# A change to a kernel

A Trainium2 kernel in raw Bass. Each change is traced through the code before it is run; then its result is given, and at the end why.

## The inputs

From the reference program:

~~~python
kernel_name = 'mk_macaron_d1_jaxref_r4_02c34a'
~~~

The reference program's inputs, by name, type and shape:

~~~text
L0_attn_x: float32 [8, 512, 256]
L0_attn_Wq: float32 [256, 256]
L0_attn_Wk: float32 [256, 256]
L0_attn_Wv: float32 [256, 256]
L0_attn_Wb: float32 [256, 4]
L0_attn_qc_w: float32 [256, 4]
L0_attn_kc_w: float32 [256, 4]
L0_attn_vc_w: float32 [256, 4]
L0_attn_fir_s: float32 [4, 64, 3]
L0_attn_fir_l: float32 [4, 64, 31]
L0_attn_gW1: float32 [1280, 128]
L0_attn_gb1: float32 [128]
L0_attn_gW2: float32 [128, 4]
L0_attn_gb2: float32 [4]
L0_attn_temp: float32 [4]
L0_attn_eps_floor: float32 [4, 4]
L0_attn_onorm_w: float32 [64]
L0_attn_Wo: float32 [256, 256]
L0_ffn_w1: float32 [256, 1024]
L0_ffn_b1: float32 [1024]
L0_ffn_w2: float32 [1024, 256]
L0_ffn_b2: float32 [256]
~~~

## The kernel

This version passes the check below. Parts that the changes do not touch are left out, as marked.

~~~python
from contextlib import ExitStack
import concourse.bass as bass
from concourse import mybir
F32 = mybir.dt.float32
F32R = mybir.dt.float32r
ALU = mybir.AluOpType
ACT = mybir.ActivationFunctionType
AX = mybir.AxisListType
SEQS, T, C = 8, 512, 256
P = 128
TILES = T // P
HALVES = C // P
HEADS, D = 4, 64
HID = 1024
KT = HID // P
CHUNK = 32
CPT = P // CHUNK
UNITS = TILES * HEADS
BR = 4
CONV = 4
GROUPS = C // 32
LONG, SHORT = 31, 3
TAPG = 8
PAD = 4 * (TAPG - 1)
WIDE = 32 + T
RING = 2
def macaron_kernel(nc, x, Wq, Wk, Wv, Wb, qc_w, kc_w, vc_w, fir_s, fir_l, gW1, gb1, gW2, gb2,
                   temp, eps_floor, onorm_w, Wo, w1, b1, w2, b2, out):
    ctx = ExitStack()
    with ctx:
        def sb(name, shape, dt=F32):
            return ctx.enter_context(nc.sbuf_tensor(name, shape, dt))
        def sem(name):
            return ctx.enter_context(nc.semaphore(name))
# ... lines 35 to 41 left out
        eye32 = sb("eye32", [P, CHUNK])
        w1_hi, w1_lo = sb("w1_hi", [P, HALVES, HID], F32R), sb("w1_lo", [P, HALVES, HID], F32R)
        w2_hi, w2_lo = sb("w2_hi", [P, KT, C], F32R), sb("w2_lo", [P, KT, C], F32R)
        wqkv_hi, wqkv_lo = sb("wqkv_hi", [P, 3, HALVES, C], F32R), sb("wqkv_lo", [P, 3, HALVES, C], F32R)
# ... lines 46 to 51 left out
        conv_col = sb("conv_col", [P, 3, HALVES, CONV])
        fir_w = sb("fir_w", [P, GROUPS, TAPG + 1, 32])
# ... lines 54 to 64 left out
        wqkv_st = flat[:, 4096:5632].rearrange("p (w k n) -> p w k n", w=3, k=HALVES)
# ... lines 66 to 91 left out
        v_shift = sb("v_shift", [P, GROUPS, WIDE])
# ... lines 93 to 126 left out
        taps_l = f_fm[:, 0, 0:GROUPS * (LONG + 1)].rearrange("p (g n) -> p g n", g=GROUPS)
        taps_s = f_fm[:, 1, 0:GROUPS * CONV].rearrange("p (g n) -> p g n", g=GROUPS)
# ... lines 129 to 157 left out
        back = [MERGE, RECUR, STATS, STAT, LOGIT, MIX, FFN_C]
        both = [MERGE, RECUR, FFN_A, STATS, LN2, V, STAT, K, LOGIT, FIR, Q, MIX, V_T, FFN_C, L_OFF]
# ... lines 160 to 164 left out
        KQV = (2, 0, 1)
# ... lines 166 to 189 left out
        def claim(pe, at, what, k=0):
# ... lines 191 to 193 left out
        def where(at, what, k=0):
            b, _, _ = content(at, what, k)
            return BANKS[b], filled[b]
        def arrive(eng, at, what, k=0):
            b, _, fills = content(at, what, k)
            eng.wait_ge(filled[b], fills)
            return BANKS[b], emptied[b]
        def copied(eng, at, what, k=0):
            b, uses, _ = content(at, what, k)
            eng.wait_ge(emptied[b], uses + 1)
        ffn_loaded = sem("ffn_loaded")
        w_loaded = sem("w_loaded")
        c_loaded = sem("c_loaded")
        const_made = sem("const_made")
        setup_dve = sem("setup_dve")
        x_loaded = sem("x_loaded")
        y_stored = sem("y_stored")
        bias1_added = sem("bias1_added")
        x2_begun = sem("x2_begun")
        bias2_added = sem("bias2_added")
        var_made = [sem(f"var_made{n}") for n in range(3)]
        std_made = [sem(f"std_made{n}") for n in range(3)]
        xn_made = [sem(f"xn_made{n}") for n in range(3)]
        next_ready = sem("next_ready")
        xhi_made = [sem(f"xhi_made{n}") for n in range(4)]
        gelu_made = [sem(f"gelu_made{n}") for n in range(2)]
        h_split = [sem(f"h_split{n}") for n in range(2)]
        h_used = [sem(f"h_used{n}") for n in range(2)]
        x1_made = sem("x1_made")
        y_made = sem("y_made")
        tap_made = sem("tap_made")
        conv_made = sem("conv_made")
        silu_made = sem("silu_made")
        v_stored = sem("v_stored")
        v_shifted = sem("v_shifted")
        kq_squared = sem("kq_squared")
        rows_made = sem("rows_made")
        nrm_made = sem("nrm_made")
        qnrm_made = sem("qnrm_made")
        qroot_made = sem("qroot_made")
        kqroot_made = sem("kqroot_made")
        l_made = sem("l_made")
# ... lines 236 to 241 stand in the diff
        ks_ready = sem("ks_ready")
        rhs_made = sem("rhs_made")
        du_ready = sem("du_ready")
        du_made = sem("du_made")
        s_ready = sem("s_ready")
        s_made = sem("s_made")
        dl_made = sem("dl_made")
        stat_squared = sem("stat_squared")
        stat_used = sem("stat_used")
        max_made = sem("max_made")
        stat_made = sem("stat_made")
        half_stats = sem("half_stats")
        pre_made = sem("pre_made")
        hm_made = sem("hm_made")
        lshift_made = sem("lshift_made")
        exp_made = sem("exp_made")
        mix_made = sem("mix_made")
        mix_squared = sem("mix_squared")
        onrm_made = sem("onrm_made")
        oroot_made = sem("oroot_made")
        norm_made = sem("norm_made")
        passed = sem("passed")
        dve_step = sem("dve_step")
# ... lines 265 to 273 stand in the diff
            one_pass(Pass("head"))
            for i in range(SEQS - 2):
                one_pass(Pass("body", i))
            one_pass(Pass("last", SEQS - 2))
            one_pass(Pass("tail", SEQS - 1))
        block = ctx.enter_context(nc.Block())
        @block.sync
        def _(sp):
            sp.sem_inc(y_stored, 1)
            loads = 0
            def load(dst, src, **kw):
                nonlocal loads
                loads += 1
                sp.dma_start(dst, src, **kw).then_inc(c_loaded, 16)
            def load_x(n):
                src = x_v[n:n + 1] if isinstance(n, int) else x_v[bass.ds(n, 1)]
                sp.dma_start(x_in[:, :, :], src.rearrange("a p t c -> (a p) t c")).then_inc(x_loaded, 16)
            load_x(0)
            sp.dma_start(w1_st, w1.rearrange("(k p) n -> p k n", p=P)).then_inc(ffn_loaded, 16)
            sp.dma_start(b1_col[:, :], b1.rearrange("(k p) -> p k", p=P), allow_slow_non_contiguous=True).then_inc(ffn_loaded, 16)
            sp.dma_start(w2_st, w2.rearrange("(k p) n -> p k n", p=P)).then_inc(ffn_loaded, 16)
            sp.dma_start(b2_st, b2.partition_broadcast(P)).then_inc(ffn_loaded, 16)
            for n, w in enumerate((Wk, Wq, Wv)):
                sp.dma_start(wqkv_st[:, n], w.rearrange("(k p) n -> p k n", p=P)).then_inc(w_loaded, 16)
            sp.dma_start(wh_st, gW1[0:C, :].rearrange("(k p) n -> p k n", p=P)).then_inc(w_loaded, 16)
            sp.dma_start(wo_st, Wo.rearrange("(k p) n -> p k n", p=P)).then_inc(w_loaded, 16)
            sp.wait_ge(const_made, ZEROED)
            load(gb1_col[:, :], gb1.rearrange("(p a) -> p a", a=1))
            for n, w in enumerate((kc_w, qc_w, vc_w)):
                load(conv_col[:, n], w.rearrange("(h p) j -> p h j", p=P))
            for s in range(CONV):
                rows = slice(32 * s, 32 * s + 32)
                load(taps_l[rows, :, 1:LONG + 1], fir_l.rearrange("h d j -> (h d) j").rearrange("(g c) j -> c g j", c=32))
                load(taps_s[rows, :, 1:SHORT + 1], fir_s.rearrange("h d j -> (h d) j").rearrange("(g c) j -> c g j", c=32))
            rows = gW1[C:C + 3 * BR * D, :].rearrange("(s d) n -> d s n", d=D)
            load(stat_rows[0], rows[:, 0:8, :])
            load(stat_rows[1][:, 0:BR, :], rows[:, 8:, :])
            br_rows = gW1[C + 3 * BR * D:, :].rearrange("(s d) n -> s d n", d=D)
            for n, pair in enumerate(((0, 1), (1, 0), (2, 3))):
                for half, b in enumerate(pair):
# ... lines 314 to 330 left out
            assert loads == C_LOADED, ("C_LOADED", loads)
            sp.wait_ge(const_made, CONST_MADE)
            def one_pass(at):
                if at.front:
# ... lines 335 to 341 left out
                    for s in range(CONV):
# ... lines 343 to 370 left out
        @block.gpsimd
        def _(pool):
            made = 0
            def make(ins):
                nonlocal made
                made += 1
                ins.then_inc(const_made, 1)
                pool.wait_ge(const_made, made)
            for t, v in ((taps_l, 0.0), (taps_s, 0.0), (wb_pad[:, :, :], 0.0), (w2g_pad[:, :, :], 0.0),
                         (gb2_col[:, :], 0.0)):
                make(pool.memset(t, v))
            assert made == ZEROED
            make(pool.memset(ident[:, :], 0.0))
            make(pool.affine_select(out=ident[:, :], in_=ident[:, :], compare_op=ALU.not_equal, fill=1.0, base=0,
                                    pattern=[[-1, P]], channel_multiplier=1))
            assert made == IDENT_MADE
            for t, v in ((low_strict[:, :], 1.0), (up_incl[:, :], 1.0), (eye32[:, :], 0.0), (x_t[:, :, :], 0.0),
                         (stat_sel, 0.0), (mean_sel, 0.0), (head_mask, 0.0), (v_shift[:, :, :], 0.0),
                         (ms_tok[:, :, :], 0.0), (mx_tok[:, :, :], 0.0)):
                make(pool.memset(t, v))
            for c in range(CPT):
                rows = slice(32 * c, 32 * c + 32)
                make(pool.affine_select(out=low_strict[rows, :], in_=low_strict[rows, :], compare_op=ALU.is_gt, fill=0.0,
                                        base=0, pattern=[[-1, CHUNK]], channel_multiplier=1))
                make(pool.affine_select(out=eye32[rows, :], in_=eye32[rows, :], compare_op=ALU.not_equal, fill=1.0,
                                        base=0, pattern=[[-1, CHUNK]], channel_multiplier=1))
            make(pool.affine_select(out=up_incl[:, :], in_=up_incl[:, :], compare_op=ALU.is_ge, fill=0.0,
                                    base=0, pattern=[[1, P]], channel_multiplier=-1))
            for half in range(2):
                part = slice(D * half, D * half + D)
                make(pool.memset(mean_sel[:, half, part], 1.0 / D))
            for par in range(2):
                for st in range(2):
                    for slot in range(BR):
                        rows = stat_sel[:, BR * (2 * par + st) + slot, D * st:D * st + D].rearrange("d (g m) -> d g m", g=2)
                        make(pool.memset(rows[:, :, 0:BR * HEADS].rearrange("d g (h s) -> d g h s", s=BR)[:, :, :, slot:slot + 1],
                                         1.0))
            for n in range(4):
                for slot in range(BR):
                    make(pool.affine_select(out=head_mask, in_=head_mask, compare_op=ALU.not_equal, fill=1.0,
# ... lines 411 to 416 stand in the diff
                    pool.wait_ge(x1_made, 2 * at.i + 2)
                    pool.sem_inc(passed, 1)
                    pool.tensor_copy(x2_tok[:, :, :], x1_tok[:, :, :]).then_inc(x2_begun, 1)
                    pool.wait_ge(x2_begun, at.i + 1)
                if at.front:
                    j = at.j
                    pool.wait_ge(x_loaded, 16 * j + 16)
                    pool.wait_ge(xn_made[0], j + 1)
                    for t in range(TILES):
# ... lines 426 to 431 stand in the diff
                        below = CHUNK - 1 - k
                        shape = [CPT * UNITS, below, k]
                        prod = l_prod[:, 0:below * k].rearrange("p (i j) -> p i j", i=below)
                        pool.tensor_tensor(prod, l_inv[:, k + 1:, k:k + 1].broadcast_to(shape),
                                           l_inv[:, k:k + 1, 0:k].broadcast_to(shape), ALU.mult).then_inc(inverted, 1)
                        n += 1
                        pool.wait_ge(inverted, INV_STEPS * j + n)
                        pool.tensor_tensor(l_inv[:, k + 1:, 0:k], l_inv[:, k + 1:, 0:k], prod, ALU.add).then_inc(inverted, 1)
                        n += 1
                        pool.wait_ge(inverted, INV_STEPS * j + n)
                    diagonal = arena[0:CPT * UNITS, 6, 0:CHUNK * CHUNK:CHUNK + 1]
                    pool.sem_inc(passed, 1)
                    pool.memset(diagonal, 1.0).then_inc(inverted, 1)
                    n += 1
                    pool.wait_ge(inverted, INV_STEPS * j + n)
                    pool.sem_inc(passed, 1)
                    pool.tensor_copy(l_turned[:, :, :], l_inv.rearrange("p i j -> p j i")).then_inc(inverted, 1)
                    n += 1
                    assert n == INV_STEPS
                    pool.wait_ge(fir_done, j + 1)
                    pool.sem_inc(passed, 1)
                    pool.memset(t_low[0:CHUNK, :, :, CHUNK:D], 0.0).then_inc(t_zeroed, 1)
                if at.back:
                    pool.wait_ge(xn_made[2], at.i + 1)
                    for t in range(TILES):
                        last = pool.tensor_tensor(x2_tok[:, t, :], x2_tok[:, t, :], b2_half[:, :], ALU.add)
                    last.then_inc(bias2_added, 1)
                    pool.wait_ge(bias2_added, at.i + 1)
            every_pass(pool, one_pass)
        @block.scalar
        def _(act):
            act.wait_ge(ffn_loaded, 4 * 16)
            def root(n, seq):
                act.wait_ge(var_made[n], seq + 1)
                act.activation(std[n], std[n], ACT.Sqrt).then_inc(std_made[n], 1)
            def high(at, n, seq, what):
                for h in range(HALVES):
                    bank, _ = arrive(act, at, what, h)
                    act.activation(xt_hi[:, h, :], bank, ACT.Copy).then_inc(xhi_made[n], 1)
            def gelu(at, f, seq, m):
# ... lines 472 to 478 left out
            def stat_square(at, n):
                t, us = n // 2, slice(HEADS * (n // 2), HEADS * (n // 2) + HEADS)
# ... lines 481 to 486 left out
            def one_pass(at):
                i, j = at.i, at.j
                def tap(m):
# ... lines 490 to 492 left out
                    act.activation(conv_acc[:, m % 2, :], bank, ACT.Identity,
                                   scale=conv_col[:, KQV[m // 2], m % 2, CONV - 1:CONV]).then_inc(tap_made, 1)
# ... lines 495 to 567 left out
                if at.front:
                    high(at, 1, j, "ln2")
                    if not at.back:
                        act.wait_ge(c_loaded, C_LOADED * 16)
                    tap(0)
# ... lines 573 to 576 left out
                if at.front:
                    tap(1)
                    silu(0)
                    tap(2)
                    silu(1)
                    tap(3)
# ... lines 583 to 590 left out
                    tap(4)
# ... lines 592 to 594 left out
                if at.front:
                    tap(5)
# ... lines 597 to 652 left out
                if at.mode == "head":
                    act.wait_ge(setup_dve, SETUP_DVE)
# ... lines 655 to 660 left out
        def _(pe):
            pe.wait_ge(const_made, IDENT_MADE)
            def gate_sums(at):
                pe.wait_ge(const_made, CONST_MADE)
                pe.wait_ge(c_loaded, C_LOADED * 16)
# ... lines 666 to 690 left out
            STEPS = [("up", m, k) for m in (0, 1) for k in range(2)]
            for m in range(2, KT):
                STEPS += [("up", m, k) for k in range(2)] + [("down", m - 2, k) for k in range(2)]
            STEPS += [("down", m, k) for m in (KT - 2, KT - 1) for k in range(2)]
            def ffn_step(at, f, seq, n):
                kind, m, k = STEPS[n]
                up, outs = ("upa", "outa") if f == 0 else ("upc", "outc")
                if kind == "up":
# ... lines 699 to 701 left out
                    elif m == 0 and k == 0:
                        copied(pe, at, "ln3", 0)
                        copied(pe, at, "ln3", 1)
                    cols = slice(P * m, P * m + P)
# ... lines 706 to 709 left out
                else:
# ... lines 711 to 719 left out
                    elif k == 1:
                        last.then_inc(h_used[f], 1)
            by_head = [(2 * half + p, p, half, slice(D * p, D * p + D), slice(D * half, D * half + D))
# ... lines 723 to 727 left out
            def merge(at):
# ... lines 729 to 733 left out
                for u in range(UNITS):
                    for q in range(2):
                        rows = slice(D * q + 32, D * q + 64)
                        last = pe.matmul(banks[q][0][D * q:D * q + 32, 32 * u:32 * u + 32], l_pair[rows, u, :], x_t[rows, u, rows],
# ... lines 738 to 746 left out
                for u in range(UNITS):
                    for q in (1, 0):
                        rows = slice(D * q, D * q + 32)
                        last = pe.matmul(banks[q][0][rows, 32 * u:32 * u + 32], t_low[rows, u // 8, u % 8, 0:CHUNK],
                                         y_pair[rows, u, :], start=True, stop=True)
# ... lines 752 to 783 left out
            def tile_step(at, t):
                i = at.i
                toks = slice(P * t, P * t + P)
# ... lines 787 to 825 left out
            def projection(at, what, m, which):
                bank, full = claim(pe, at, what, m)
                cols = slice(P * m, P * m + P)
                for k in range(HALVES):
                    last = product3(pe, bank, wqkv_hi[:, which, k, cols], wqkv_lo[:, which, k, cols], xt_hi[:, k, :],
# ... lines 831 to 860 left out
            def k_products(at):
                grams = [claim(pe, at, "gram", b) for b in range(2)]
                pe.sem_inc(passed, 1)
                for u in range(UNITS // 2):
                    t, half = u // HALVES, u % HALVES
                    for c in range(CPT):
                        cols = slice(P * t + CHUNK * c, P * t + CHUNK * c + CHUNK)
                        for b in range(2):
                            rows = slice(D * b, D * b + D)
                            last = pe.matmul(grams[b][0][32 * c:32 * c + 32, 32 * u:32 * u + 32], qk_fm[rows, half, 0, cols],
                                             qk_fm[rows, half, 0, cols], start=True, stop=True)
                            if u == UNITS // 2 - 1 and c == CPT - 1:
                                last.then_inc(grams[b][1], 1)
            def attend(at, r):
                banks = [claim(pe, at, f"at{r}", p) for p in range(2)]
                pe.sem_inc(passed, 1)
                for n in range(4):
                    t, half = 2 * r + n // 2, n % 2
                    toks = slice(P * t, P * t + P)
                    for p in range(2):
                        rows = slice(D * p, D * p + D)
                        last = pe.matmul(banks[p][0][:, P * n:P * n + P], qk_fm[rows, half, 0, toks], qk_fm[rows, half, 1, toks],
                                         start=True, stop=True)
                        if n == 3:
                            last.then_inc(banks[p][1], 1)
            def off_diagonal(at, what):
                banks = [claim(pe, at, what, p) for p in range(2)]
                pe.sem_inc(passed, 1)
                wide = what == "lhalf"
                for u in range(UNITS // 2):
                    t, half = u // HALVES, u % HALVES
                    for q in (1,) if wide else (0, 1):
                        later = slice(P * t + D * q, P * t + D * q + D)
                        sooner = slice(P * t, P * t + D) if wide else slice(P * t + D * q, P * t + D * q + 32)
                        width = D if wide else CHUNK
                        for p in range(2):
                            rows = slice(D * p, D * p + D)
                            last = pe.matmul(banks[p][0][D * q:D * q + D, width * u:width * u + width],
                                             qk_fm[rows, half, 0, later], qk_fm[rows, half, 0, sooner], start=True, stop=True)
                            if u == UNITS // 2 - 1 and q == 1:
                                last.then_inc(banks[p][1], 1)
            def firs(at, a, slots):
                fir = [claim(pe, at, "fir", 2 * a + p) if slots[0] == 0 else where(at, "fir", 2 * a + p) for p in range(2)]
                for n in slots:
                    for p in range(2):
                        for g in range(2):
                            col = D * (1 - p if n else p) + 32 * g
                            group = 2 * (2 * a + p) + g
                            at_t = 4 * (n - 1) if n else PAD
                            last = pe.matmul(fir[p][0][col:col + 32, :], fir_w[:, group, n - 1 if n else TAPG, :],
                                             v_shift[:, group, at_t:at_t + T], start=(n < 2), stop=(n in (0, TAPG)))
                        if n == TAPG:
                            last.then_inc(fir[p][1], 1)
            def one_pass(at):
                i, j = at.i, at.j
                if at.back:
                    merge(at)
                    for p in range(2):
                        claim(pe, at, "rec", p)
                    claim(pe, at, "state")
                    for t in range(TILES):
# ... lines 922 to 929 stand in the diff
                    gate_f(at, 2)
                    gate_f(at, 3)
                    pe.wait_ge(dl_made, TILES * i + TILES)
                    for h in range(HEADS):
                        turn(at, "dv_t", h, lambda t: dv_tok[:, HEADS * t + h, :, :].rearrange("p s d -> p (s d)"))
                if at.front:
                    turn_rows(at, "ln2", xn_made[1], j + 1)
                if at.back:
                    for h in range(HEADS):
                        copied(pe, at, "dv_t", h)
                        gate_d(at, h)
                if at.front:
                    copied(pe, at, "ln2", 0)
                    copied(pe, at, "ln2", 1)
                    if not at.back:
                        pe.wait_ge(setup_dve, SETUP_LARGE)
                    projection(at, "v", 0, 2)
                if at.back:
                    pe.wait_ge(max_made, i + 1)
                    bank, full = claim(pe, at, "stat")
                    for t in range(TILES):
                        for n, src in enumerate((ms_tok, ms_tok, mx_tok, mx_tok)):
                            src = src[:, :, :].rearrange("p u s -> p (u s)")
                            last = pe.matmul(bank[32 * n:32 * n + 32, P * t:P * t + P],
                                             src[:, BR * HEADS * t:BR * HEADS * t + 32], ident[:, :], start=True, stop=True)
                    last.then_inc(full, 1)
                if at.front:
                    projection(at, "v", 1, 2)
                    projection(at, "k", 0, 0)
                    beta(at)
                    projection(at, "k", 1, 0)
                if at.back:
                    pe.wait_ge(stat_made, i + 1)
                    gate_stats(at)
                if at.front:
                    projection(at, "q", 0, 1)
                    beta_turn(at)
                    pe.wait_ge(silu_made, 6 * j + 4)
                    to_tok(at, "k_t", lambda h: qk_fm[:, h, 0, :])
                    k_products(at)
                    projection(at, "q", 1, 1)
                    bank, full = claim(pe, at, "hidden")
                    for k in range(HALVES):
                        last = product3(pe, bank, wh_hi[:, k, :], wh_lo[:, k, :], xt_hi[:, k, :], xt_lo[:, k, :],
                                        k == 0, k == HALVES - 1)
                    last.then_inc(full, 1)
                if at.back:
                    bank, full = claim(pe, at, "logit")
                    for h in range(HEADS):
                        pe.wait_ge(hm_made, HEADS * i + h + 1)
                        last = pe.matmul(bank[32 * h:32 * h + 32, :], w2g_pad[:, h % 2, :], pre[:, h, :],
# ... lines 981 to 986 stand in the diff
                    copied(pe, at, "logit")
                    turn(at, "logit_t", 0, lambda t: lg_fm[:, P * t:P * t + P])
                if at.front:
                    firs(at, 0, range(1, 9))
                    pe.wait_ge(silu_made, 6 * j + 6)
                    to_tok(at, "q_t", lambda h: qk_fm[:, h, 1, :])
                    firs(at, 1, range(0, 6))
                if at.back:
                    pe.wait_ge(norm_made, i + 1)
                    for h in range(HALVES):
                        turn(at, "mix_t", h, lambda t: xn_tok[:, t, P * h:P * h + P])
                if at.front:
                    firs(at, 1, range(6, 7))
                if at.back:
                    copied(pe, at, "mix_t", 0)
                    copied(pe, at, "mix_t", 1)
                    for b in range(2):
                        bank, full = claim(pe, at, "wo", b)
                        for t in (2 * b, 2 * b + 1):
                            for k in range(HALVES):
                                rows = slice(P * t, P * t + P)
                                last = product3(pe, bank[:, C * (t % 2):C * (t % 2) + C], xt_hi[:, k, rows], xt_lo[:, k, rows],
                                                wo_hi[:, k, :], wo_lo[:, k, :], k == 0, k == HALVES - 1)
                        last.then_inc(full, 1)
                if at.front:
                    firs(at, 1, range(7, 9))
                    to_tok(at, "v_t", lambda h: v_fm[:, h, :])
                    copied(pe, at, "fir", HEADS - 1)
                    for t in range(TILES):
                        turn(at, "f_t", t, lambda h: f_fm[:, h, P * t:P * t + P])
                    off_diagonal(at, "lhalf")
                attend_at, pair_at, next_at = 16, 20, len(STEPS) - 4
                if at.back:
                    turn_rows(at, "ln3", xn_made[2], i + 1)
                if at.front:
                    attend(at, 0)
                if at.back:
                    for n in range(attend_at):
                        ffn_step(at, 1, i, n)
                if at.front:
                    attend(at, 1)
                if at.back:
                    for n in range(attend_at, pair_at):
                        ffn_step(at, 1, i, n)
                if at.front:
                    off_diagonal(at, "lpair")
                if at.back:
                    for n in range(pair_at, next_at):
                        ffn_step(at, 1, i, n)
                if at.next:
                    turn_rows(at, "next", xn_made[0], j + 2)
                if at.back:
                    for n in range(next_at, len(STEPS)):
                        ffn_step(at, 1, i, n)
                if at.front:
                    copied(pe, at, "v_t", 1)
                    copied(pe, at, "lpair", 0)
                    copied(pe, at, "lpair", 1)
            every_pass(pe, one_pass)
        @block.vector
        def _(dve):
            setup = 0
            def step(ins):
                nonlocal setup
                setup += 1
                ins.then_inc(setup_dve, 1)
            def settle():
                dve.wait_ge(setup_dve, setup)
            def split_weights(hi, lo, staged):
                dims = (slice(None),) * len(hi.shape)
# ... lines 1057 to 1070 stand in the diff
                step(dve.reciprocal(tinv_col[:, :], temp_col[:, :]))
                settle()
                step(dve.tensor_tensor(gbt_col[:, :], gb2_col[:, :], tinv_col[:, :], ALU.mult))
                step(dve.tensor_scalar(floor_b[:, :, :], floor_b[:, :, :], 1e-7, 0.1, ALU.max, ALU.min))
                step(dve.tensor_scalar(wo_st, wo_st, onorm_col[:, 0:1], None, ALU.mult))
                settle()
                split_weights(wo_hi, wo_lo, wo_st)
                split_weights(wb_hi, wb_lo, wb_pad[:, :, :])
            def gate_weights(at):
                bank, read = arrive(dve, at, "sums", 0)
                step(dve.tensor_tensor(gate_w[:, :, :], gate_w[:, :, :], bank[:, 0:3 * P].rearrange("p (b n) -> p b n", b=3),
                                       ALU.add))
                settle()
                dve.sem_inc(read, 1)
                bank, read = arrive(dve, at, "sums", 1)
                step(dve.tensor_copy(stat_all, bank[:, 0:2 * P].rearrange("p (b n) -> p b n", b=2)))
                settle()
                dve.sem_inc(read, 1)
                for g in range(4):
                    rows = slice(32 * g, 32 * g + 32)
                    for s in range(2):
                        h = STAT_HEADS[s][g]
                        step(dve.tensor_scalar(gate_st[rows, s, :], stat_all[rows, h % 2, :], head_mask[rows, h:h + 1], None,
                                               ALU.mult))
            for bank in emptied:
                dve.sem_inc(bank, 1)
            def one_pass(at):
                i, j = at.i, at.j
                links = at.count(lambda m: DVE_STEPS[m])
                n = 0
                def link(ins):
                    nonlocal n
                    n += 1
                    ins.then_inc(dve_step, 1)
                    dve.wait_ge(dve_step, links + n)
                def stats(k, src):
                    for t in range(TILES):
                        last = dve.bn_stats(bn[:, t, :], src[:, t, :])
                    link(last)
                    dve.sem_inc(passed, 1)
# ... lines 1111 to 1114 left out
                def normalise(k, seq, src):
                    dve.wait_ge(std_made[k], seq + 1)
                    link(dve.reciprocal(rstd[:, :], std[k]))
                    for t in range(TILES):
                        last = dve.tensor_scalar(xn_tok[:, t, :], src[:, t, :], mv[k][:, t, 0:1], rstd[:, t:t + 1],
                                                 ALU.subtract, ALU.mult)
                    last.then_inc(xn_made[k], 1)
                def low(k, seq, what):
                    for h in range(HALVES):
                        bank, read = arrive(dve, at, what, h)
                        dve.wait_ge(xhi_made[k], 2 * seq + h + 1)
                        ins = dve.tensor_tensor(xt_lo[:, h, :], bank, xt_hi[:, h, :].bitcast(F32), ALU.subtract)
# ... lines 1127 to 1140 left out
                def residual(what, dst, base, made=None):
                    for b in range(2):
                        bank, read = arrive(dve, at, what, b)
                        two = slice(2 * b, 2 * b + 2)
                        link(dve.scalar_tensor_tensor(out=dst[:, two, :], in0=bank.rearrange("p (t c) -> p t c", t=2),
                                                      scalar=0.5, in1=base[:, two, :], op0=ALU.mult, op1=ALU.add))
                        dve.sem_inc(read, 1)
                        dve.sem_inc(made, 1)
                def conv(m):
                    bank, read = arrive(dve, at, "vkq"[m // 2], m % 2)
                    w = conv_col[:, KQV[m // 2], m % 2, :]
                    acc = conv_acc[:, m % 2, :]
                    dve.wait_ge(tap_made, 6 * j + m + 1)
                    for s in range(1, CONV):
                        link(dve.scalar_tensor_tensor(out=acc[:, s:], in0=bank[:, 0:T - s], scalar=w[:, CONV - 1 - s:CONV - s],
                                                      in1=acc[:, s:], op0=ALU.mult, op1=ALU.add))
                    dve.sem_inc(read, 1)
                    dve.sem_inc(conv_made, 1)
                def stat_sum(n):
                    us, slots = slice(HEADS * (n // 2), HEADS * (n // 2) + HEADS), slice(2 * (n % 2), 2 * (n % 2) + 2)
# ... lines 1161 to 1163 left out
                def per_row(v, m):
                    return v.unsqueeze(2).broadcast_to([P, UNITS, m])
# ... lines 1166 to 1168 left out
                def max_of_f(t):
                    us = slice(HEADS * t, HEADS * t + HEADS)
                    dve.tensor_reduce(mx_tok[:, us, 0:2], f_tok[:, us, :, :], AX.X, ALU.max)
                def max_of_d(t):
                    us = slice(HEADS * t, HEADS * t + HEADS)
                    dve.tensor_reduce(mx_tok[:, us, 2:4], dv_tok[:, us, :, :], AX.X, ALU.max)
                def right_side(t):
                    dve.wait_ge(ks_ready, (TILES - 1) * i + t)
                    for p in range(2):
                        for half in range(HALVES):
                            h = 2 * half + p
                            u = HEADS * t + h
                            last = dve.scalar_tensor_tensor(out=rhs_tok[:, p, half, :], in0=psum[:, 5 + p, D * half:D * half + D],
                                                            scalar=c2n[:, u:u + 1], in1=c1v[:, u // 8, u % 8, :],
                                                            op0=ALU.mult, op1=ALU.add)
                    last.then_inc(rhs_made, 1)
                def delta_out(t):
                    reads = [arrive(dve, at, "o", 2 * t + p)[1] for p in range(2)]
                    us = slice(HEADS * t, HEADS * t + HEADS)
                    for p in range(2):
                        ins = dve.tensor_tensor(dv_tok[:, us, 0, :][:, p::2, :],
                                                psum[:, p, 0:HALVES * D].rearrange("p (h d) -> p h d", h=HALVES),
                                                inv[:, 1, us][:, p::2].unsqueeze(2).broadcast_to([P, HALVES, D]), ALU.mult)
# ... lines 1192 to 1200 left out
                    bank, read = arrive(dve, at, "x12", 1)
                    dve.tensor_copy(x_t[64:96, :, 96:128], bank[64:96, :].rearrange("p (u j) -> p u j", j=CHUNK)).then_inc(read, 1)
                    front_split(2)
                    bank, read = arrive(dve, at, "y2", 0)
                    dve.tensor_copy(y_half[:, 0, :], bank[0:D, :]).then_inc(read, 1)
                    max_of_f(0)
                    bank, read = arrive(dve, at, "xab", 1)
                    dve.tensor_copy(x_t[0:D, UNITS // 2:, D:P], bank[0:D, :].rearrange("p (u j) -> p u j", j=D)).then_inc(read, 1)
                    max_of_f(1)
                    front_split(3)
                    stat_sum(0)
                    delta_out(0)
                    front_split(4)
                    right_side(1)
                    max_of_d(0)
                    stat_sum(1)
                    front_split(5)
                    delta_out(1)
                    stat_sum(2)
                    right_side(2)
                    front_split(6)
                    max_of_d(1)
                    max_of_f(2)
                    max_of_f(3)
                    delta_out(2)
                    front_split(7)
                    right_side(3)
                    stat_sum(3)
                else:
                    dve.wait_ge(x_loaded, 16)
                    stats(0, x_in)
                    normalise(0, j, x_in)
                    dve.wait_ge(ffn_loaded, 4 * 16)
                    split_weights(w1_hi, w1_lo, w1_st)
                    low(0, j, "first")
                    split_weights(w2_hi, w2_lo, w2_st)
                    step(dve.tensor_scalar(b2_half[:, :], b2_st, 0.5, None, ALU.mult))
                    assert setup == SETUP_FFN
                    for m in range(KT):
# ... lines 1240 to 1254 stand in the diff
                    dve.wait_ge(bias1_added, j + 1)
                    if at.back:
                        dve.wait_ge(x2_begun, i + 1)
                    residual("outa", x1_tok, x_in, x1_made)
                    stats(1, x1_tok)
                if at.back:
                    stat_sum(4)
                    delta_out(3)
                if at.front:
                    normalise(1, j, x1_tok)
                if at.back:
                    stat_sum(5)
                    max_of_d(2)
                    max_of_d(3)
                if at.front:
                    low(1, j, "ln2")
                    if not at.back:
                        gate_weights(at)
                        assert setup == SETUP_DVE, ("SETUP_DVE", setup)
                if at.back:
                    stat_sum(6)
                    stat_sum(7)
                    dve.wait_ge(stat_used, 2 * TILES * i + 2 * TILES)
                    dve.sem_inc(max_made, 1)
                def hidden(h):
                    bank, read = arrive(dve, at, "gate", h)
                    link(dve.tensor_tensor(pre[:, h, :], bank, hid_fm[:, :], ALU.add))
                    dve.sem_inc(read, 1)
                    dve.sem_inc(pre_made, 1)
                def attend(r):
                    for p in range(2):
                        bank, read = arrive(dve, at, f"at{r}", p)
                        dve.tensor_tensor(at_tok[:, 8 * r + p:8 * r + 8:2, :], bank.rearrange("p (n i) -> p n i", n=4),
                                          up_incl[:, :].unsqueeze(1).broadcast_to([P, 4, P]), ALU.mult).then_inc(read, 1)
                def k_rows():
                    bank, read = arrive(dve, at, "beta_t")
                    link(dve.tensor_copy(rows_tok[:, 1, :].rearrange("p (t h) -> p t h", t=TILES),
                                         bank[:, 0:TILES * 32].rearrange("p (t h) -> p t h", t=TILES)[:, :, 0:HEADS]))
                    dve.sem_inc(read, 1)
# ... lines 1294 to 1298 left out
                    link(dve.tensor_tensor(c1[:, :], rows_tok[:, 1, :], inv[:, 0, :], ALU.mult))
                    link(dve.scalar_tensor_tensor(out=c2n[:, :], in0=c1[:, :], scalar=-1.0, in1=inv[:, 0, :],
                                                  op0=ALU.mult, op1=ALU.mult))
                    for b in range(2):
                        bank, read = arrive(dve, at, "gram", b)
                        shape = [P, UNITS // 2, CHUNK]
                        link(dve.tensor_tensor(l_tok[:, b::2, :], bank[:, 0:UNITS // 2 * CHUNK].rearrange("p (u j) -> p u j", j=CHUNK),
                                               c2n[:, b::2].unsqueeze(2).broadcast_to(shape), ALU.mult))
                        dve.sem_inc(read, 1)
                    dve.tensor_tensor(l_tok[:, :, :], l_tok[:, :, :],
                                      low_strict[:, :].unsqueeze(1).broadcast_to([P, UNITS, CHUNK]), ALU.mult).then_inc(l_made, 1)
# ... lines 1310 to 1316 left out
                def off_diagonal(what):
                    for p in range(2):
                        bank, read = arrive(dve, at, what, p)
                        if what == "lhalf":
                            dve.tensor_tensor(l_half[:, :, p::2, :], bank[D:P, :].rearrange("p (g u j) -> p g u j", g=2, j=D),
                                              c2n[D:P, :].rearrange("p (g u) -> p g u", g=2)[:, :, p::2].unsqueeze(3)
                                              .broadcast_to([D, 2, UNITS // 4, D]), ALU.mult).then_inc(read, 1)
                        else:
                            dve.tensor_tensor(l_pair[:, p::2, :], bank[:, 0:UNITS // 2 * CHUNK].rearrange("p (u j) -> p u j", j=CHUNK),
                                              c2n[:, p::2].unsqueeze(2).broadcast_to([P, UNITS // 2, CHUNK]),
                                              ALU.mult).then_inc(read, 1)
# ... lines 1328 to 1343 left out
                if at.back:
# ... lines 1345 to 1353 left out
                    link(dve.tensor_tensor(lg[:, :, :], lg[:, :, :], per_row(linv[:, :], BR), ALU.mult))
                    rows = lg[:, :, :].rearrange("p (t h) b -> p t (h b)", t=TILES)
                    link(dve.tensor_tensor(rows, rows, floor_b[:, :, :].rearrange("p h b -> p (h b)").unsqueeze(1)
                                           .broadcast_to([P, TILES, HEADS * BR]), ALU.max))
                    link(dve.tensor_reduce(lsum[:, :], lg[:, :, :], AX.X, ALU.add))
                    link(dve.reciprocal(linv[:, :], lsum[:, :]))
                    link(dve.tensor_tensor(mix_w[:, :, :], lg[:, :, :], per_row(linv[:, :], BR), ALU.mult))
                    for src, s in ((f_tok, 0), (dv_tok, 2)):
                        link(dve.tensor_tensor(src[:, :, :, :], src[:, :, :, :],
                                               mix_w[:, :, s:s + 2].unsqueeze(3).broadcast_to([P, UNITS, 2, D]), ALU.mult))
# ... lines 1364 to 1367 left out
                if at.back:
                    dve.wait_ge(mix_squared, i + 1)
                    link(dve.tensor_reduce(oss[:, :], sq_u, AX.X, ALU.add))
                    dve.tensor_scalar(onrm[:, :], oss[:, :], 1.0 / D, 1e-5, ALU.mult, ALU.add).then_inc(onrm_made, 1)
                    dve.wait_ge(oroot_made, i + 1)
                    link(dve.reciprocal(oinv[:, :], onrm[:, :]))
                    dve.tensor_tensor(xn_u, f_tok[:, :, 0, :], per_row(oinv[:, :], D), ALU.mult).then_inc(norm_made, 1)
# ... lines 1375 to 1381 left out
                if at.back:
                    dve.wait_ge(x2_begun, i + 1)
                    for b in range(2):
                        bank, read = arrive(dve, at, "wo", b)
                        two = slice(2 * b, 2 * b + 2)
# ... lines 1387 to 1426 left out
def kernel(**inputs):
# ... lines 1428 to 1433 left out
    for name in [f"L0_attn_{n}" for n in _INS] + [f"L0_ffn_{n}" for n in _FFN]:
        a = _np.ascontiguousarray(inputs[name])
        arrays[f"in_{name}"] = a
        args.append(nc.dram_tensor(f"in_{name}", a.shape, _mybir.dt.from_np(a.dtype), kind="ExternalInput").ap())
# ... lines 1438 to 1441 left out
~~~

## The check

Each version is built for the chip and then run in the instruction-level simulator with its race detector on. The run must end, and the outputs must be finite and agree with the reference within bounds. A version can fail by a data race, a semaphore race, a deadlock, NaN or inf, wrong values, a read of memory that it has not written, or a refusal by the build. The simulator fills memory that was never written with NaN and refuses most reads of bytes that still belong to an earlier tile.

## Change 1, to the kernel above

~~~diff
--- before.py
+++ after.py
@@ -236,6 +236,7 @@
         l_stored, l_loaded = sem("l_stored"), sem("l_loaded")
         inverted = sem("inverted")
         t_stored, t_loaded = sem("t_stored"), sem("t_loaded")
+        fir_w_made = sem("fir_w_made")
         fir_done = sem("fir_done")
         c1v_made = sem("c1v_made")
         t_zeroed = sem("t_zeroed")
@@ -265,9 +266,10 @@
         INV_STEPS = 2 * (CHUNK - 2) + 2
         T_LOADS = CPT + 2 * (CPT - 1)
         DVE_STEPS = {"head": 49, "body": 82, "last": 77, "tail": 38}
-        CONST_MADE, C_LOADED, SETUP_DVE = 60, 57, 36
+        CONST_MADE, C_LOADED, SETUP_DVE = 60, 57, 32
         ZEROED, IDENT_MADE = 5, 7
-        SETUP_FFN, SETUP_LARGE = 5, 26
+        SETUP_W1 = 2
+        SETUP_FFN, SETUP_LARGE = 5, 22
         x_v = x.rearrange("b (t p) c -> b p t c", p=P)
         out_v = out.rearrange("b (t p) c -> b p t c", p=P)
         def every_pass(eng, one_pass):
@@ -411,6 +413,17 @@
                                             base=-(32 * n + slot), pattern=[[-BR, HEADS]], channel_multiplier=1))
             assert made == CONST_MADE, ("CONST_MADE", made)
             pool.wait_ge(setup_dve, SETUP_FFN)
+            def fir_weights(s):
+                rows = slice(32 * s, 32 * s + 32)
+                shape = [32, GROUPS, TAPG, 32]
+                e = eye32[rows, :].unsqueeze(1).broadcast_to([32, GROUPS * TAPG, 32]).rearrange("p (g n) c -> p g n c", g=GROUPS)
+                tap = taps_l[rows, :, 3 - s:3 - s + 4 * (TAPG - 1) + 1:4]
+                pool.tensor_tensor(fir_w[rows, :, 0:TAPG, :], e, tap.unsqueeze(3).broadcast_to(shape), ALU.mult) \
+                    .then_inc(fir_w_made, 1)
+                pool.wait_ge(fir_w_made, 2 * s + 1)
+                pool.tensor_tensor(fir_w[rows, :, TAPG, :], eye32[rows, :].unsqueeze(1).broadcast_to([32, GROUPS, 32]),
+                                   taps_s[rows, :, 3 - s:4 - s].broadcast_to([32, GROUPS, 32]), ALU.mult).then_inc(fir_w_made, 1)
+                pool.wait_ge(fir_w_made, 2 * s + 2)
             def one_pass(at):
                 if at.back:
                     pool.wait_ge(y_stored, 16 * at.i + 1)
@@ -426,6 +439,10 @@
                         last = pool.tensor_tensor(x_in[:, t, :], x_in[:, t, :], b2_half[:, :], ALU.add)
                     last.then_inc(bias1_added, 1)
                     pool.wait_ge(bias1_added, j + 1)
+                    if not at.back:
+                        pool.wait_ge(c_loaded, C_LOADED * 16)
+                        for s in range(CONV):
+                            fir_weights(s)
                     pool.wait_ge(l_loaded, 64 * j + 64)
                     n = 0
                     for k in range(1, CHUNK - 1):
@@ -922,8 +939,10 @@
                         tile_step(at, t)
                 else:
                     turn_rows(at, "first", xn_made[0], j + 1)
-                    pe.wait_ge(setup_dve, SETUP_FFN)
+                    pe.wait_ge(setup_dve, SETUP_W1)
                     for n in range(len(STEPS)):
+                        if STEPS[n] == ("down", 0, 0):
+                            pe.wait_ge(setup_dve, SETUP_FFN)
                         ffn_step(at, 0, j, n)
                     gate_sums(at)
                 if at.back:
@@ -981,6 +1000,8 @@
                                          start=True, stop=True)
                     last.then_inc(full, 1)
                 if at.front:
+                    if not at.back:
+                        pe.wait_ge(fir_w_made, 2 * CONV)
                     pe.wait_ge(v_shifted, 64 * j + 64)
                     firs(at, 0, range(0, 1))
                 if at.back:
@@ -1057,14 +1078,6 @@
                 step(dve.tensor_copy(hi[dims], staged))
                 settle()
                 step(dve.tensor_tensor(lo[dims], staged, hi[dims].bitcast(F32), ALU.subtract))
-            def fir_weights(s):
-                rows = slice(32 * s, 32 * s + 32)
-                shape = [32, GROUPS, TAPG, 32]
-                e = eye32[rows, :].unsqueeze(1).broadcast_to([32, GROUPS * TAPG, 32]).rearrange("p (g n) c -> p g n c", g=GROUPS)
-                tap = taps_l[rows, :, 3 - s:3 - s + 4 * (TAPG - 1) + 1:4]
-                step(dve.tensor_tensor(fir_w[rows, :, 0:TAPG, :], e, tap.unsqueeze(3).broadcast_to(shape), ALU.mult))
-                step(dve.tensor_tensor(fir_w[rows, :, TAPG, :], eye32[rows, :].unsqueeze(1).broadcast_to([32, GROUPS, 32]),
-                                       taps_s[rows, :, 3 - s:4 - s].broadcast_to([32, GROUPS, 32]), ALU.mult))
             def small_weights():
                 step(dve.tensor_scalar(temp_col[:, :], temp_col[:, :], 0.2, 10.0, ALU.max, ALU.min))
                 settle()
@@ -1240,15 +1253,13 @@
                         split(0, j, m)
                         if m == 0:
                             dve.wait_ge(w_loaded, 5 * 16)
-                            split_weights(wqkv_hi, wqkv_lo, wqkv_st)
-                        elif m == 1:
+                        if m < 3:
+                            split_weights(wqkv_hi[:, KQV[m]], wqkv_lo[:, KQV[m]], wqkv_st[:, KQV[m]])
+                        elif m == 3:
                             split_weights(wh_hi, wh_lo, wh_st)
-                        elif m == 3:
+                        elif m == 4:
                             dve.wait_ge(const_made, CONST_MADE)
                             dve.wait_ge(c_loaded, C_LOADED * 16)
-                        if 3 <= m < 7:
-                            fir_weights(m - 3)
-                        elif m == 7:
                             small_weights()
                             assert setup == SETUP_LARGE, ("SETUP_LARGE", setup)
                 if at.front:
~~~

### Trace

1. The diff, in order.
 - A semaphore `fir_w_made` is added.
 - `SETUP_DVE` goes from 36 to 32 and `SETUP_LARGE` from 26 to 22. `SETUP_W1 = 2` is new.
 - `fir_weights` moves from the vector block to the gpsimd block; it touches `fir_w`, `eye32`, `taps_l`, `taps_s`.
 - Pool calls it four times in the head pass, after `bias1_added` and before the `l_loaded` wait.
 - PE waits `SETUP_W1` before the head's feed-forward, then `SETUP_FFN` before `("down", 0, 0)`.
 - PE waits `fir_w_made >= 2 * CONV` before the head's first `firs`.
 - The DVE body of `fir_weights` goes.
 - The `wqkv` split becomes three splits at m = 0, 1, 2; `wh` moves to m = 3; `small_weights` and its two waits move to m = 4.

2. Setup counts. Each `split_weights` makes two steps. `w1` gives 2, `w2` gives 4, `b2_half` gives 5, which is `SETUP_FFN`. Old: `wqkv` 2, `wh` 2, eight FIR steps, then small weights up to 26, so small weights make 26 - 5 - 4 - 8 = 9. New: 5 + 6 + 2 + 9 = 22, matching `SETUP_LARGE`. The remainder to the end was 10 and 22 + 10 = 32, matching `SETUP_DVE`. Both asserts hold.

3. `SETUP_W1`: can value 2 be met without the `w1_lo` write? The steps are copy (1), `settle()`, subtract (2), then `low(0, ...)`, then the `w2` copy (3). All increments come from DVE instructions. The Trainium skill's tensor engine page says VectorE's queue is strict FIFO, and step 3 comes after step 2 and after `low`, which waits on `filled` and `xhi_made`. Value 2 therefore stands for both `w1` writes.

4. `STEPS` by hand: up 0 (k 0, 1), up 1 (k 0, 1), up 2 (k 0, 1), then `("down", 0, 0)`. The first six steps read `w1_hi`, `w1_lo`, `xt_hi`, `xt_lo`. The first use of `w2` is the seventh, and the PE wait for 5 stands before it. Later downs follow on the same queue. The `w2` bytes are covered.

5. What orders `xt_lo` before the first up step? The old wait for 5 came after `low(0, j, "first")` on DVE and so covered it; the wait for 2 does not. `ffn_step` prints `elif m == 0 and k == 0:` with `copied(pe, at, "ln3", 0)` and `copied(..., 1)`, and the branch in front of it sits in three omitted lines. An `elif` for `ln3` implies an `if` for the other feed-forward. In a body pass that feed-forward reads `xt_lo` made by the next sequence's `low`, where no setup wait helps, so an operand wait has to exist there or elsewhere in omitted code. `next_ready` is declared and no printed line uses it. The deciding lines are left out. The printed structure supports a wait, but this is the weakest point.

6. Can the earlier PE start deadlock? The ups need `w1` and the `low` results. DVE reaches `low` after `turn_rows(at, "first", ...)` and ACT's `high`; then it does the `w2` split and `b2_half`, which wait only on loads that `ffn_loaded` already covered. PE's wait for 5 thus depends on no down step. DVE's `split(0, j, 0)` needs ACT's gelu from up 0, which PE has already issued. The chain runs forward.

7. Could gelu output overwrite staging still being read, now that up 0 can precede the `w2` split? `w1_st` and `w2_st` definitions, like gelu's target, are omitted. `wqkv_st` at `flat[:, 4096:5632]` was already read at m = 0 after gelu had begun, so feed-forward scratch already ran beside live staging in that region. The splits at m = 1 and 2, and `wh` at m = 3, extend that reading; `wo_st` was already read at m = 7 and is now read at m = 4. No printed writer lands in `flat` in that window.

8. `wqkv_hi[:, KQV[m]]`: m = 0, 1, 2 give 2, 0, 1, so each of Wv, Wk, Wq is split once. The integer index leaves [P, 2, 256]; `dims` has three slices; `wqkv_st[:, n]` and `conv_col[:, n]` use the same partial indexing. The wait `w_loaded >= 80` stands at m = 0 before all of them. PE's `SETUP_LARGE` wait precedes every projection. Shapes and order agree.

9. Pool inputs. `eye32` is built by pool with a `const_made` wait after each make. `taps_l` and `taps_s` come from DMAs that increment `c_loaded`; the wait is for all 57 * 16, and `loads == C_LOADED` is asserted. The zero column and padding come from memsets before `ZEROED`. For s = 0 the taps are columns 3, 7, ..., 31; for s = 3 they are 0, 4, ..., 28, within 32. All operands are fp32 SBUF on partitions 32s to 32s + 31, so GpSimd's lack of a PSUM path is not touched. Every read byte has a writer.

10. `fir_w_made`: s = 0 gives 1, 2; s = 1 gives 3, 4; s = 3 gives 7, 8. Pool waits after each, so the increments are serial, and PE's wait for 8 is the whole set. The groups 0..7 of `TAPG` plus slot 8 fill `fir_w` for each row block, 128 partitions in all. PE reads it only in `firs`, and the wait precedes the first `firs(at, 0, range(0, 1))`.

11. Does anything overwrite the taps in `f_fm` while pool reads? FIR results can reach `f_fm` only after PE's `firs`, which follows `fir_w_made >= 8`. That closes through the filled bank. `gate_weights` on DVE writes `stat_all` and `gate_st`, whose homes are omitted; before, DVE order put them after the tap reads. No printed line aliases them to `f_fm[:, 0, 0:256]` or `f_fm[:, 1, 0:32]`.

12. Pool cycle check. `bias1_added` is raised before `fir_weights`, so DVE's wait for it is not delayed. The sync loads need `const_made` from pool's earlier makes. The `l_loaded` wait comes afterwards, and `l_made` does not depend on the FIR weights. The PE wait for 8 therefore ends.

13. Weighing: counts, order and handoff all resolve. The riskiest new access is PE's early read of `xt_lo`, for which the printed `elif` implies a paired operand wait in omitted lines; the moved `fir_w` write is closed by `pe.wait_ge(fir_w_made, 2 * CONV)`. The forecast is a pass, with a race as the main residual risk.

Verdict before the run: it passes the check (chance of passing: 80 in 100).

### Result

The version passed the check.

## Why change 1 passed

A near version failed with a data race:

~~~text
RaceCondition: Serialization hazard (Pool instruction with Q7 core 0 reading SBUF partitions 32-47 then Pool instruction with Q7 core 2 reading SBUF partitions 32-47): the earlier instruction is Pool instruction #73 and engine Pool is only synchronized with Pool instructions through #69 when the current instruction issues; two Q7 cores both reading, or both writing, the same 16 SBUF partitions at the same time can corrupt data and hang the Pool engine (seen on trn2 hardware). Make the Pool engine wait for the earlier instruction's completion before it issues the current one.
Earlier instruction:
[cut]
~~~

From that version to this one:

~~~diff
--- before.py
+++ after.py
@@ -419,7 +419,10 @@
                 e = eye32[rows, :].unsqueeze(1).broadcast_to([32, GROUPS * TAPG, 32]).rearrange("p (g n) c -> p g n c", g=GROUPS)
                 tap = taps_l[rows, :, 3 - s:3 - s + 4 * (TAPG - 1) + 1:4]
-                pool.tensor_tensor(fir_w[rows, :, 0:TAPG, :], e, tap.unsqueeze(3).broadcast_to(shape), ALU.mult)
+                pool.tensor_tensor(fir_w[rows, :, 0:TAPG, :], e, tap.unsqueeze(3).broadcast_to(shape), ALU.mult) \
+                    .then_inc(fir_w_made, 1)
+                pool.wait_ge(fir_w_made, 2 * s + 1)
                 pool.tensor_tensor(fir_w[rows, :, TAPG, :], eye32[rows, :].unsqueeze(1).broadcast_to([32, GROUPS, 32]),
                                    taps_s[rows, :, 3 - s:4 - s].broadcast_to([32, GROUPS, 32]), ALU.mult).then_inc(fir_w_made, 1)
+                pool.wait_ge(fir_w_made, 2 * s + 2)
             def one_pass(at):
                 if at.back:
@@ -999,5 +1002,5 @@
                 if at.front:
                     if not at.back:
-                        pe.wait_ge(fir_w_made, CONV)
+                        pe.wait_ge(fir_w_made, 2 * CONV)
                     pe.wait_ge(v_shifted, 64 * j + 64)
                     firs(at, 0, range(0, 1))
~~~

The riskiest place is the boundary between `fir_weights` on Pool and the Pool instructions that follow it. The deciding rule comes from the message: two Q7 cores must not read the same 16 partitions at once, so Pool has to wait for the earlier instruction's completion. The GPSIMD page of the Trainium skill likewise says that consecutive Pool instructions are no barrier between the cores.

For s = 1, `rows` is 32 to 63, so core 0, counted from the operand's start, reads 32-47. The next compute on Pool after `fir_weights` is the `l_inv` product over `CPT * UNITS` = 64 partitions. The printed `arena[0:CPT * UNITS, ...]` suggests a start at 0, which gives 32-47 to core 2. That matches the message; instruction #73 is likely an s = 1 product, and the later one likely that first `l_inv` product.

The near version had no Pool wait inside `fir_weights`. Being synchronized only through #69 fits `pool.wait_ge(bias1_added, j + 1)` as its last completion wait. In the passing version `pool.wait_ge(fir_w_made, 2 * s + 2)` reaches 4 after s = 1 and 8 after s = 3, so all eight products finish first. The `bias1_added` wait guards the other side, against the 128-partition `x_in` adds. In the kernel before the change the products ran on DVE, where no Q7 core is involved.

On a chip. No chip run of this version is shown, and a pass in the simulator leaves that open.

The trace in hindsight. Step 10 came nearest: "Pool waits after each, so the increments are serial" names the guarding waits, but only for counting. No step asked which Q7 core reads which partitions when the start moves from 32 to 0, and step 13 put the main risk elsewhere. Recounted: 5 + 6 + 2 + 9 = 22, plus 10 gives 32; six ups precede `("down", 0, 0)`; `fir_w_made` ends at 8. Step 5 guessed the `xt_lo` wait from left-out lines, and steps 7 and 11 rested on unprinted buffer homes. The pass shows the simulator found no race there, though the guarding lines stay unseen.

To carry over. When work on a 32-partition slice moves to Pool, compare the start partition of its operands with those of the Pool instructions before and after it, and look for a completion wait wherever different Q7 cores would touch the same 16 partitions.
